# A change to a kernel

A Trainium2 kernel in raw Bass. Each change is traced through the code before it is run; then its result is given, and at the end why.

## The inputs

From the reference program:

~~~python
kernel_name = 'mk_hybrid_d1_jaxref_r4_aa5c6a'
~~~

The reference program's inputs, by name, type and shape:

~~~text
L0_attn_a_x: float32 [4, 1024, 256]
L0_attn_a_M_init: float32 [256, 256]
L0_attn_a_eta_w: float32 [256]
L0_attn_a_eta_b: float32 [1]
L0_attn_a_alpha_w: float32 [256]
L0_attn_a_alpha_b: float32 [1]
L0_attn_a_gate_w: float32 [256]
L0_attn_a_gate_b: float32 [1]
L0_attn_a_vg_w1: float32 [256, 256]
L0_attn_a_vg_w2: float32 [256, 256]
L0_attn_b_Wqkv: float32 [768, 256]
L0_attn_b_bqkv: float32 [768]
L0_attn_b_Wo: float32 [256, 256]
L0_attn_b_bo: float32 [256]
L0_ffn_gate_w: float32 [8, 256]
L0_ffn_w_gate: float32 [8, 256, 352]
L0_ffn_w_up: float32 [8, 256, 352]
L0_ffn_w_down: float32 [8, 352, 256]
L0_ffn_sw_gate: float32 [256, 352]
L0_ffn_sw_up: float32 [256, 352]
L0_ffn_sw_down: float32 [352, 256]
L0_ffn_shared_gate_w: float32 [1, 256]
~~~

## The kernel

This version passes the check below. Parts that the changes do not touch are left out, as marked.

~~~python
import concourse.bass as bass
from concourse import mybir
from contextlib import ExitStack
F32 = mybir.dt.float32
I32 = mybir.dt.int32
U32 = mybir.dt.uint32
BF16 = mybir.dt.bfloat16
ALU = mybir.AluOpType
ACT = mybir.ActivationFunctionType
AX = mybir.AxisListType
P = 128
B, S, D = 4, 1024, 256
TOKENS = B * S
NT = TOKENS // P
KD = D // P
E, TOPK, I = 8, 2, 352
SHARED = E
IP = -(-I // P) * P
KI = IP // P
NBT = (TOKENS * TOPK) // P + E
NB = NBT - 1
# ... lines 22 to 28 stand in the diff
GU = 2 * I
NS = NT + NB
EPS = 1e-5
# ... lines 32 to 37 left out
def ffn_phase(nc, tag, X, stats, ident, ones, work, W, weights_loaded, xn_d, ys, out=None):
# ... lines 39 to 41 left out
    with ctx:
        sb = lambda n, s, d=F32: ctx.enter_context(nc.sbuf_tensor(f"{tag}_{n}", s, d))
        sem = lambda n: new_semaphore(nc, sems, f"{tag}_{n}")
# ... lines 45 to 51 stand in the diff
        got = [work[:, NT - (g + 1) * GS * TOPK:NT - g * GS * TOPK, :].rearrange("p (t k) d -> p t k d", k=TOPK) for g in range(GOT)]
        rows = iter(range(-(-(2 * D + SRC * XW) // D), NT))
        row = lambda: work[:, next(rows), :]
# ... lines 55 to 57 left out
        yb = [row() for u in range(2)]
        mv = sb("mv", [P, NT, 2])
        rstd = sb("rstd", [P, NT])
        eps = sb("eps", [P, 1])
# ... lines 62 to 67 stand in the diff
        iotab = sb("iotab", [1, NBT])
        one256 = sb("one256", [P, NT * E])
        choices = lambda: row().rearrange("p (t e) -> p t e", e=E)
        eq = choices()
        pk = [choices() for k in range(TOPK)]
# ... lines 73 to 76 left out
        cw = sb("cw", [P, NT, XW - D])
        pick = sb("pick", [P, NBT, TOPK]); y_weight = sb("y_weight", [P, NBT])
        sg = sb("sg", [P, NT])
        both = choices()
# ... lines 81 to 94 left out
        tile1 = sb("tile1", [P, CH], BF16)
        lane = sb("lane", [P, 1])
        dump = sb("dump", [P, NBT])
# ... lines 98 to 103 stand in the diff
        bex = sb("bex", [1, NBT])
# ... lines 105 to 111 stand in the diff
        var_done = sem("var_done"); std_done = sem("std_done"); rstd_ready = sem("rstd_ready")
# ... lines 113 to 119 stand in the diff
        T_done = sem("T_done"); srcT_ready = sem("srcT_ready")
        g_done = sem("g_done"); u_done = sem("u_done"); silu_done = sem("silu_done")
        hid_ready = sem("hid_ready"); hT_done = sem("hT_done"); hidT_ready = sem("hidT_ready")
        d_done = sem("d_done"); d_used = sem("d_used")
        y_ready = sem("y_ready")
# ... lines 125 to 131 stand in the diff
        LAST = NA + NB
        kind = lambda n: "shared" if n < NA else "routed" if n < LAST else "late"
        UNROLL = {"shared": 2, "routed": SRC, "late": 2}
        runs = []
        n = 0
        while n < NS:
            k, width = kind(n), UNROLL[kind(n)]
            like = n
            while NA <= n < LAST and like + 2 < NS and kind(n - 3) == kind(like + 2) == k:
                like += 1
            times = (like - n) // width
# ... lines 143 to 154 stand in the diff
        @block.sync
        def _(sp):
            for n in range(LOOK):
                sp.wait_ge(src_ready, n + 1)
# ... lines 159 to 170 stand in the diff
                sp.dma_start(got[place_of(g)[0]][:, :, :, :], results[:, g * GS:(g + 1) * GS, :, :]
# ... lines 172 to 180 stand in the diff
            if out is not None:
                for g in FOURS:
                    if g in POOLS:
                        sp.wait_ge(by_pool, POOLS.index(g) + 1)
                    else:
                        sp.wait_ge(by_dve, DVES.index(g) + 1)
                        sp.wait_ge(d_used, (g + 1) * GS)
                    sp.dma_start(out[:, g * GS:(g + 1) * GS, :], X[:, g * GS:(g + 1) * GS, :]).then_inc(out_stored, 16)
                sp.wait_ge(out_stored, 16 * len(FOURS))
        @block.gpsimd
        def _(pool):
# ... lines 192 to 204 left out
            nc.gpsimd.iota(dump[:, :], [[P, NBT]], base=TOPK * (TOKENS + 1), channel_multiplier=1,
                           allow_small_or_imprecise_dtypes=True).then_inc(consts_done, 1)
            def fetch(j):
                u = j % SRC
# ... lines 209 to 214 stand in the diff
                ).then_inc(src_loaded[u], 16)
            def send(j):
                pool.wait_ge(y_ready, j + 1)
                pool.sem_inc(due, 1)
                nc.gpsimd.indirect_dma_start(
# ... lines 220 to 231 stand in the diff
                    fetch(j + AHEAD)
                send(j)
            for done, g in enumerate(POOLS):
# ... lines 235 to 239 left out
                pool.wait_ge(d_used, t + GS)
                nc.gpsimd.tensor_tensor(X[:, t:t + GS, :], X[:, t:t + GS, :], at[:, :, 0, :], ALU.add).then_inc(by_pool, 1)
# ... lines 242 to 244 left out
        def _(act):
            nc.scalar.preload_act_table(ACT.Sqrt)
            act.wait_ge(var_done, 1)
            nc.scalar.activation(rstd[:, :], mv[:, :, 1], ACT.Sqrt, bias=eps[:, :]).then_inc(std_done, 1)
# ... lines 249 to 255 stand in the diff
            def gates_out():
                act.wait_ge(lg_ready, 1)
                nc.scalar.activation(half_gate[:, LOOK:], lg[:, LOOK:, E], ACT.Tanh, scale=0.5).then_inc(sg_all, 1)
            def source_out(n, u):
                act.wait_ge(T_done, n + 1)
                nc.scalar.copy(srcT[u][:, :, :].rearrange("p k t -> p (k t)"), psT[:, 0:D]).then_inc(srcT_ready, 1)
# ... lines 262 to 264 left out
            def hidden_out(n, u):
                act.wait_ge(hT_done, n + 1)
                nc.scalar.copy(hidT[u][:, :, :].rearrange("p k t -> p (k t)"), psH[:, 0:IP]).then_inc(hidT_ready, 1)
# ... lines 268 to 270 left out
            def y_out(n, s, sent=None):
                act.wait_ge(d_done, n + 1)
                if sent is not None:
                    act.wait_ge(y_sent[(s - 2) % SRC], sent)
                nc.scalar.activation(yb[s % 2][:, :], psD[:, 0:D], ACT.Copy, scale=y_weight[:, bass.ds(n - NA, 1)]).then_inc(y_ready, 1)
            def choice_weights():
                act.wait_ge(chosen, 2)
                nc.scalar.activation(half_gap[:, :], gap[:, :], ACT.Tanh, scale=0.5).then_inc(cw_done, 1)
# ... lines 279 to 298 stand in the diff
                    choice_weights()
                before = here - 1
                if NA <= before and (k == "routed" or before < LAST):
                    j = before - NA
                    y_out(n - 1, j % SRC, None if j < 2 else i * 16 + ((j - 2) // SRC + 1) * 16)
# ... lines 304 to 313 left out
        def _(dve):
# ... lines 315 to 317 left out
            nc.vector.memset(cw[:, :, :], 0.0)
            for t in range(NT):
                nc.vector.bn_aggr(mv[:, t, :], stats[:, t, :])
            dve.drain().then_inc(var_done, 1)
            dve.wait_ge(std_done, 1)
# ... lines 323 to 335 stand in the diff
                dve.drain()
            def gates_of_rest():
                dve.wait_ge(sg_all, 1)
                nc.vector.tensor_scalar(sg[:, LOOK:], half_gate[:, LOOK:], 0.5, 0.5, ALU.mult, ALU.add)
                dve.drain()
            def choose_first():
# ... lines 342 to 344 left out
                dve.drain().then_inc(lg_ready, 1)
                choose(0)
                gates_of_rest()
            def choice_weights():
# ... lines 349 to 351 left out
                last.then_inc(cw_ready, 1)
# ... lines 353 to 431 left out
            def slots():
                dve.wait_ge(inv_done, CH // PIECE)
# ... lines 434 to 448 left out
            def block_experts():
                nc.vector.tensor_tensor(ble[:, :, :], bend[0:1, None, :].to_broadcast([1, NBT, E]),
                                        iotab[:, :, None].to_broadcast([1, NBT, E]), ALU.is_le)
                dve.drain()
                nc.vector.tensor_reduce(bex[:, :], ble[:, :, :], AX.X, ALU.add)
                dve.drain()
# ... lines 455 to 461 stand in the diff
                if routed is not None:
                    weight_of(n, routed)
                dve.wait_ge(silu_done, n + 1)
                nc.vector.tensor_tensor(hid[u][:, 0:I], silu[u][:, :], psU[u][:, 0:I], ALU.mult).then_inc(hid_ready, 1)
            def add_shared(n, u, t):
                dve.wait_ge(d_done, n + 1)
                nc.vector.scalar_tensor_tensor(X[:, t, :], psD[:, 0:D], sg[:, bass.ds(t, 1)], X[:, t, :],
                                               ALU.mult, ALU.add).then_inc(d_used, 1)
            def combine(g, shared_added):
                u, before = place_of(g)
                at, t = got[u], g * GS
                dve.wait_ge(got_loaded[u], 16 * (before + 1))
                nc.vector.tensor_tensor(at[:, :, 0, :], at[:, :, 0, :], at[:, :, 1, :], ALU.add)
                dve.drain()
                dve.wait_ge(d_used, shared_added)
                nc.vector.tensor_tensor(X[:, t:t + GS, :], X[:, t:t + GS, :], at[:, :, 0, :], ALU.add).then_inc(by_dve, 1)
                dve.wait_ge(by_dve, DVES.index(g) + 1)
                dve.sem_inc(got_used[u], 1)
            def row_stats(t):
# ... lines 481 to 510 stand in the diff
                i = n - LOOK - 4
                if i == 0:
                    choice_weights()
                step(n, n, 0, "shared", finding.get(n, (lambda: one_hots(i)) if 0 <= i < CH // PIECE else None))
            for n0, times, k in runs:
# ... lines 516 to 522 left out
            def stats_of(first, end):
                if out is None:
                    if first // GS in POOLS:
                        dve.wait_ge(by_pool, POOLS.index(first // GS) + 1)
                    for t in range(first, end):
                        row_stats(t)
            for n in range(LAST, NS):
                t = n - NB
                step(n, n, 0, "late")
# ... lines 532 to 569 stand in the diff
                    last = nc.tensor.matmul(psL[:, x * (E + 1):(x + 1) * (E + 1)], extra_T[x % 2][:, k, :],
                                            W["gate_up"][:, k, (E + 1) * GU:], start=(k == 0), stop=(k == KD - 1))
                if x == EX - 1:
                    last.then_inc(l_lg, 1)
# ... lines 574 to 578 left out
            def inverse(i):
                pe.wait_ge(inv_ready, i + 1)
                pe.wait_ge(lane_done, i + 1)
                for c in range(PIECE):
                    last = nc.tensor.matmul(psI, hot_p[i % 2][:, c, :], hot_id[i % 2][:, c, :, :].rearrange("p a j -> p (a j)"),
                                            start=(i == 0 and c == 0), stop=(i == CH // PIECE - 1 and c == PIECE - 1))
# ... lines 585 to 601 stand in the diff
                if isinstance(n, int) and 2 <= n < LOOK + 2:
                    pe.wait_ge(sg_done, n - 1)
                shared = isinstance(e, int) and e == SHARED
                look = isinstance(n, int) and n < LOOK
                for half, (bank, done) in enumerate(((psG, g_done), (psU, u_done))):
                    first = I * (1 - half) if shared else I * half
                    width = I + E + 1 if look and half == 0 else I
                    for k in range(KD):
                        last = nc.tensor.matmul(bank[u][:, 0:width], srcT[u][:, k, :],
# ... lines 611 to 620 stand in the diff
                    pe.wait_ge(hidT_ready, n)
                for k in range(KI):
                    last = nc.tensor.transpose(psH[:, k * P:(k + 1) * P], hid[u][:, k * P:(k + 1) * P], ident[:, :])
                last.then_inc(hT_done, 1)
            def down(n, u, e, before):
# ... lines 626 to 631 stand in the diff
                    pe.wait_ge(d_used, n - NB)
                for k in range(KI):
                    last = nc.tensor.matmul(psD[:, 0:D], hidT[u][:, k, :], W["down"][:, k, e, :],
                                            start=(k == 0), stop=(k == KI - 1))
                last.then_inc(d_done, 1)
            def expert(n, k):
# ... lines 638 to 660 stand in the diff
                    ranks()
                next_e = expert(n + 1, kind(here + 1)) if more else None
                if here and before_e is None:
# ... lines 664 to 673 stand in the diff
            for n0, times, k in runs:
                if n0 == NA:
# ... lines 676 to 689 left out
HALVES = P // CHUNK
# ... lines 691 to 693 left out
def memory_phase(nc, tag, X, x_loaded, stats, ident, ones, work, m0T, w1T, w2T, weights_loaded, rates_w, rates_b, gate_w, gate_b, later_loads):
# ... lines 695 to 697 left out
    with ctx:
        sb = lambda n, s, d=F32: ctx.enter_context(nc.sbuf_tensor(f"{tag}_{n}", s, d))
        sem = lambda n: new_semaphore(nc, sems, f"{tag}_{n}")
# ... lines 701 to 716 left out
        half = sb("half", [P, HALVES])
# ... lines 718 to 735 left out
        ps = [ctx.enter_context(nc.psum_tensor(f"{tag}_ps{i}", [P, 512], F32)) for i in range(8)]
        psO = [ps[0:2], ps[2:4]]; psU = ps[4:6]; psE = ps[6]; psF = ps[7]
        psT, psM, psG, psK = ps[0:2], ps[2], ps[5:7], ps[7]
# ... lines 739 to 742 left out
        n_ready = sem("n_ready"); T_done = sem("T_done"); xT_ready = sem("xT_ready"); mean_done = sem("mean_done")
# ... lines 744 to 783 left out
        def _(act):
            nc.scalar.preload_act_table(ACT.Sqrt)
            def scales(b):
                tiles = slice(b * TB, (b + 1) * TB)
                act.wait_ge(var_done, b + 1)
                nc.scalar.activation(rstd[:, tiles], mv[:, tiles, 1], ACT.Sqrt, bias=eps[:, :]).then_inc(std_done, 1)
                act.wait_ge(ss_done, b + 1)
                nc.scalar.sqrt(nrm[:, tiles], ss[:, tiles]).then_inc(nrm_done, 1)
            def chunks_out(b, cc, u):
                act.wait_ge(T_done, cc * 2 + (b * TB + u + 1))
# ... lines 794 to 821 left out
            def step(tq, v, first=False):
# ... lines 823 to 834 left out
                nc.scalar.copy(Erow[0:ROWS, :], psE[0:ROWS, D:2 * D]).then_inc(Erow_ready, 1)
# ... lines 836 to 841 left out
        def _(dve):
# ... lines 843 to 869 left out
            def normalise(t, u):
                nc.vector.tensor_scalar(xn[u][:, :], X[:, t, :], mv[:, t, 0:1], rstd[:, bass.ds(t, 1)],
                                        ALU.subtract, ALU.mult).then_inc(n_ready, 1)
# ... lines 873 to 918 left out
            with dve.Fori(0, NC // 2) as tt:
                for u in range(2):
# ... lines 921 to 924 left out
                    nc.vector.tensor_reduce(ea[:, t, :], sig[u][:, :, 0:CHUNK], AX.X, ALU.add).then_inc(ea_ready, 1)
# ... lines 926 to 947 left out
            def step(tq, v, no_result, first=False):
# ... lines 949 to 964 left out
                for j in range(KD):
                    dve.wait_ge(h_ready, t * KD + (j + 1))
                    nc.vector.tensor_reduce(hs[:, j, :], h[q][:, j, :, c, :], AX.X, ALU.add).then_inc(hs_ready, 1)
# ... lines 968 to 1012 left out
            def result(tq, v, i):
                t = pair_tile(tq, v, i)
                dve.wait_ge(f_done, tq * 8 + (v - 2) * 2 + (i + 1))
                nc.vector.tensor_tensor(X[:, t, :], X[:, t, :], psF[:, 0:D], ALU.add).then_inc(f_used, 1)
# ... lines 1017 to 1026 left out
        def _(pe):
            def rows_in(t, u, first=False):
                pe.wait_ge(n_ready, t + 1)
                if not first:
                    pe.wait_ge(xT_ready, t - 1)
                for k in range(KD):
                    last = nc.tensor.transpose(psT[u][:, k * P:(k + 1) * P], xn[u][:, k * P:(k + 1) * P], ident[:, :])
                last.then_inc(T_done, 1)
                for k in range(KD):
                    last = nc.tensor.matmul(psM[:, bass.ds((t + k * NT) * 4, 4)], xn[u][:, k * P:(k + 1) * P],
                                            mean_w[:, t, :], start=True, stop=True)
                last.then_inc(mean_done, 1)
# ... lines 1039 to 1151 left out
NG = HEADS // GROUP
CT = 4
CW = CT * P
NCH = TOKENS // CW
QT = S // P
HALF = 512
PARTS = 3
PART_RUNS = [(0, PARTS, 0, 0), (3, 2, 0, 1), (5, 1, 0, 2)]
# ... lines 1160 to 1164 left out
SLOTS = 2 * QT
# ... lines 1166 to 1171 left out
class HandedOn:
    def __init__(self, sb, sem):
# ... lines 1174 to 1181 left out
        self.loaded = [sem(f"loaded{g}") for g in range(NG)]
# ... lines 1183 to 1195 left out
def load_one(sp, a, b, g, n, qk_d, v_d):
# ... lines 1197 to 1200 left out
    row, count, q_part, k_part = PART_RUNS[i]
    part = (q_part, k_part)[w]
    dst = (a.qs, a.ks)[w][g]
    sp.dma_start(dst[row * HD:(row + count) * HD, :, :].rearrange("p r t -> p (r t)"),
                 qk_d[w, b, g, part:part + count, :, :, :].rearrange("s d r t -> (s d) (r t)")).then_inc(a.loaded[g], 16)
# ... lines 1206 to 1210 left out
        last = nc.tensor.matmul(out[j:j + 32, :], stationary[:, j:j + 32], moving, start=True, stop=True,
                                tile_position=(0, j), skip_group_check=True)
# ... lines 1213 to 1237 left out
        last = nc.tensor.matmul(bank[0:GROUP * 3, q * P:(q + 1) * P],
                                a.mx3[:, v * (QT // 2) + q, :, :].rearrange("p r c -> p (r c)"),
                                identb[:, :], start=True, stop=True)
    last.then_inc(a.mxT_done, 1)
def maxima_out(nc, act, a, bank, b, g, v):
    act.wait_ge(a.mxT_done, before(b, g, 2) + (v + 1))
    nc.scalar.copy(a.mxT[g % 2][:, v * HALF:(v + 1) * HALF], bank[0:GROUP * 3, :]).then_inc(a.mxT_ready, 1)
# ... lines 1245 to 1254 left out
        sem = lambda n: new_semaphore(nc, sems, f"{tag}_{n}")
# ... lines 1256 to 1258 left out
def qkv_phase(nc, tag, X, stats, ident, identb, wqk, wv, bqk, bv, weights_loaded, a, qk_d, v_d):
# ... lines 1260 to 1262 left out
    with ctx:
        sb = lambda n, s, d=F32: ctx.enter_context(nc.sbuf_tensor(f"{tag}_{n}", s, d))
        sem = lambda n: new_semaphore(nc, sems, f"{tag}_{n}")
        xn = [sb(f"xn{j}", [P, D]) for j in range(CT)]
        xT = [sb(f"xT{u}", [P, KD, CW]) for u in range(2)]
        mv = sb("mv", [P, NT, 2]); rstd = sb("rstd", [P, NT]); eps = sb("eps", [P, 1])
        NM = 2 * KD
# ... lines 1270 to 1272 left out
        ps = [ctx.enter_context(nc.psum_tensor(f"{tag}_ps{i}", [P, 512], F32)) for i in range(6)]
        psT, psQ, psV = ps[0:2], ps[2:4], ps[4:6]
        psS = ctx.enter_context(nc.psum_tensor(f"{tag}_psS", [P, 2, HALF], F32))
        var_done = sem("var_done"); std_done = sem("std_done")
        n_ready = sem("n_ready"); T_done = sem("T_done"); xT_ready = sem("xT_ready")
# ... lines 1278 to 1283 left out
        BESIDE, MAX_AT = 3, NM + CT
# ... lines 1285 to 1291 left out
        def _(sp):
            for c in range(NCH):
                u = c % 2
                b, half = divmod(c, NCH // B)
# ... lines 1296 to 1301 left out
                for j in range(CT):
                    sp.wait_ge(v_ready, c * CT + j + 1)
                    sp.dma_start(v_d[b, :, half * CT + j, :], vt[u][j][:, :, :].rearrange("p h c -> p (h c)")).then_inc(v_stored[u], 16)
# ... lines 1305 to 1333 left out
        def _(act):
            nc.scalar.preload_act_table(ACT.Sqrt)
            act.wait_ge(var_done, 1)
            nc.scalar.activation(rstd[:, :], mv[:, :, 1], ACT.Sqrt, bias=eps[:, :]).then_inc(std_done, 1)
            def rows_out(c):
                act.wait_ge(T_done, c + 1)
# ... lines 1340 to 1346 left out
            def middle(c, m):
                act.wait_ge(rest_ready, c * NM + m + 1)
                nc.scalar.copy(parts[c % 2][m][:, 1, :], rest[m][:, :]).then_inc(mid_ready, 1)
# ... lines 1350 to 1365 left out
        def _(dve):
# ... lines 1367 to 1387 left out
            for c in range(NCH):
                u = c % 2
                if c + 1 < NCH:
                    dve.wait_ge(T_done, c + 1)
# ... lines 1392 to 1408 left out
        def _(pe):
            def rows_in(c):
                pe.wait_ge(n_ready, c * CT + CT)
                if c:
                    pe.wait_ge(xT_ready, c)
                for k in range(KD):
                    for j in range(CT):
                        last = nc.tensor.transpose(psT[k][:, j * P:(j + 1) * P], xn[j][:, k * P:(k + 1) * P], ident[:, :])
                last.then_inc(T_done, 1)
            def maxima(c, i):
                for g, v in early_maxima(c, i):
                    if v == 0:
                        pe.wait_ge(a.loaded[g], 16 * (LOADS - 1))
# ... lines 1422 to 1452 left out
    first = (s + LEAD) % SLOTS * SHARE
# ... lines 1454 to 1460 left out
def units_before(b, g, s):
    uses = lambda g, s: len(taken_along(b, g, s)[2]) + (s in SUMS_T)
    here = sum(uses(gg, x) for gg in range(g) for x in range(SLOTS)) + sum(uses(g, x) for x in range(s))
# ... lines 1464 to 1471 left out
def scores_phase(nc, tag, X, ident, identb, bo, a, qk_d, v_d, O):
# ... lines 1473 to 1475 left out
    with ctx:
        sb = lambda n, s, d=F32: ctx.enter_context(nc.sbuf_tensor(f"{tag}_{n}", s, d))
        sem = lambda n: new_semaphore(nc, sems, f"{tag}_{n}")
        qs, ks, va, loaded, v_loaded = a.qs, a.ks, a.va, a.loaded, a.v_loaded
# ... lines 1480 to 1520 left out
        def _(act):
# ... lines 1522 to 1529 left out
            def sums_out(b, g, h):
                act.wait_ge(pv_done, before(b, g, 2 * SLOTS) + 2 * (h + 1) * QT)
                nc.scalar.copy(osb[h][:, :], psO[:, :]).then_inc(o_ready, 1)
# ... lines 1533 to 1552 left out
        def _(dve):
# ... lines 1554 to 1564 left out
            def slots(b, g, which, first=False):
                for s in which:
                    use, bank = units_before(b, g, s)
                    nb, ng, which_max = taken_along(b, g, s)
                    for v in which_max:
                        dve.wait_ge(s_done, use + 1)
                        maximum_reduction(nc, a, psS[bank], ng, v).then_inc(s_used, 1)
                        use, bank = use + 1, 1 - bank
# ... lines 1573 to 1585 left out
            use, bank = units_before(B - 1, NG - 1, SLOTS)
            divide(B - 1, NG - 1, 1, use, bank)
        @block.tensor
        def _(pe):
# ... lines 1590 to 1599 left out
            def scores(b, g, s, r, first=False):
                half, kt = divmod(s, QT)
                bank = bank_of_exps(b, g, exps_of(b, g).index((s, r)), first)
                by_columns(nc, bank[:, :], ks[g][0:MROWS, r, kt * P:(kt + 1) * P],
                           qs[g][0:MROWS, r, half * HALF:(half + 1) * HALF]).then_inc(e_done, 1)
            def sums(b, g, s, part, first=False):
                half, kt = divmod(s, QT)
# ... lines 1607 to 1610 left out
                if kt == 0 and part == 0 and not first:
                    pe.wait_ge(o_ready, before(b, g, 2) + half)
# ... lines 1613 to 1618 left out
            def unit(b, g, s, ng, v, use, bank, first=False):
                if not (first and use < 2):
                    pe.wait_ge(s_used, use - 1)
                maximum_products(nc, a, psS[bank], ng, v).then_inc(s_done, 1)
# ... lines 1623 to 1628 left out
            def slots(b, g, which, first=False, last=False):
                nb, ng = following(b, g)
                pb, pg = (b, g - 1) if g else (b - 1, NG - 1)
                for s in which:
                    use, bank = units_before(b, g, s)
# ... lines 1634 to 1643 left out
                    for part in range(2):
                        scores(b, g, s, 2 * part, first and s == 0)
                        for v in units[part:part + 1]:
                            unit(b, g, s, mg, v, use, bank, first)
                            use, bank = use + 1, 1 - bank
# ... lines 1649 to 1670 left out
            use, bank = units_before(B - 1, NG - 1, SLOTS)
            sums_T(B - 1, NG - 1, 1, use, bank)
def out_projection_phase(nc, tag, X, stats, ident, wo, weights_loaded, O):
# ... lines 1674 to 1676 left out
    with ctx:
        sb = lambda n, s, d=F32: ctx.enter_context(nc.sbuf_tensor(f"{tag}_{n}", s, d))
        sem = lambda n: new_semaphore(nc, sems, f"{tag}_{n}")
        o = [sb(f"o{u}", [P, D]) for u in range(4)]
        oT = [sb(f"oT{u}", [P, KD, P]) for u in range(2)]
        psT = [ctx.enter_context(nc.psum_tensor(f"{tag}_psT{u}", [P, 512], F32)) for u in range(2)]
# ... lines 1683 to 1735 left out
def memory_moe_attention_moe_kernel(nc, x, m0T, w1T, w2T, rates_w, rates_b, gate_w, gate_b,
                                    gate_up, down_a, down_b, wqk, wv, wo, bqk, bv, bo, out):
    ctx = ExitStack()
    with ctx:
        def alloc(where, name, shape, dtype=F32):
            return where.enter_context(nc.sbuf_tensor(name, shape, dtype))
        X = alloc(ctx, "X", [P, NT, D])
        stats = alloc(ctx, "stats", [P, NT, 6])
        ident = alloc(ctx, "ident", [P, P]); identb = alloc(ctx, "identb", [P, P], BF16)
# ... lines 1745 to 1753 left out
        sem = lambda n: ctx.enter_context(nc.semaphore(n))
# ... lines 1755 to 1822 left out
def kernel(**inputs):
# ... lines 1824 to 1835 left out
    routed = np.concatenate([moe("w_gate"), moe("w_up")], axis=2).transpose(1, 0, 2).reshape(D, E * GU)
    router = np.concatenate([moe("gate_w"), moe("shared_gate_w")]).T
    gate_up = np.concatenate([routed, moe("sw_up"), moe("sw_gate"), router], axis=1)
    down = experts("down")
# ... lines 1840 to 1845 left out
        "gate_up": tiles(gate_up),
# ... lines 1847 to 1863 left out
~~~

## The check

Each version is built for the chip and then run in the instruction-level simulator with its race detector on. The run must end, and the outputs must be finite and agree with the reference within bounds. A version can fail by a data race, a semaphore race, a deadlock, NaN or inf, wrong values, a read of memory that it has not written, or a refusal by the build. The simulator fills memory that was never written with NaN and refuses most reads of bytes that still belong to an earlier tile.

## Change 1, to the kernel above

~~~diff
--- before.py
+++ after.py
@@ -22,7 +22,7 @@
 XW = D + 16
 SRC = 6
 AHEAD = 4
-LOOK = 8
+LOOK = 4
 BESIDE = (TOKENS // P - LOOK) // LOOK
 NA = LOOK + 16
 PIECE = 8
@@ -45,7 +45,7 @@
         GS = 4
         flat = work[:, :, :].rearrange("p t d -> p (t d)")
         GOT = 3
-        SRCL = 4
+        SRCL = 5
         srcT = [flat[:, u * D:(u + 1) * D].rearrange("p (k t) -> p k t", k=KD) for u in range(2)]
         src = [flat[:, 2 * D + u * XW:2 * D + (u + 1) * XW] for u in range(SRC)]
         assert 2 * D + SRCL * XW <= (NT - GOT * GS * TOPK) * D
@@ -62,6 +62,7 @@
         lg = sb("lg", [P, NT, E + 1])
         EX = NT - LOOK
         extra_T = [row().rearrange("p (k t) -> p k t", k=KD) for u in range(2)]
+        extra_src = [row() for u in range(BESIDE)]
         half_gate = sb("half_gate", [P, NT]); half_gap = sb("half_gap", [P, NT])
         iota8 = sb("iota8", [P, E])
         upper = sb("upper", [P, P])
@@ -98,6 +99,9 @@
         hot_p = [sb(f"hot_p{u}", [P, PIECE, P], BF16) for u in range(2)]
         hot_j = sb("hot_j", [P, PIECE, NBT], BF16)
         hot_id = [sb(f"hot_id{u}", [P, PIECE, 2, NBT], BF16) for u in range(2)]
+        late_src = src[:SRCL] + [hot[:, :, :].rearrange("p c j -> p (c j)")[:, h * 2 * D:(h + 1) * 2 * D].bitcast(F32)
+                                 for hot in hot_p for h in range(PIECE * P // (2 * D))]
+        LATES = len(late_src)
         place = sb("place", [P, NBT]); empty = sb("empty", [P, NBT]); row_of = sb("row_of", [P, NBT])
         slots_i = sb("slots_i", [P, NBT, 2], I32)
         ble = sb("ble", [1, NBT, E])
@@ -105,7 +109,8 @@
         bexi = sb("bexi", [1, NBT], I32)
         ps = [ctx.enter_context(nc.psum_tensor(f"{tag}_ps{i}", [P, 512], F32)) for i in range(8)]
         psT, psH, psG, psU, psD = ps[0], ps[1], ps[2:4], ps[4:6], ps[6]
-        psL = ps[7]
+        psX = (ps[7], psT)
+        psL = psD[:, D:2 * D]
         psR = (ps[7][:, 0:NT * E], ps[7][:, NT * E:2 * NT * E])
         psI = ps[7][:, 0:2 * NBT]
         consts_done = sem("consts_done"); ones_set = sem("ones_set")
@@ -113,7 +118,9 @@
         x_src = sem("x_src"); x_T = sem("x_T"); x_srcT = sem("x_srcT"); l_lg = sem("l_lg"); lg_ready = sem("lg_ready")
         sg_done = sem("sg_done"); sg_all = sem("sg_all"); chosen = sem("chosen"); rank_done = sem("rank_done"); cw_done = sem("cw_done")
         bex_done = sem("bex_done"); slots_ready = sem("slots_ready"); inv_ready = sem("inv_ready"); inv_done = sem("inv_done")
-        xn_stored = [sem(f"xn_stored{u}") for u in range(SRC)]
+        xn_stored = [sem(f"xn_stored{u}") for u in range(2)]
+        x_stored = [sem(f"x_stored{u}") for u in range(BESIDE)]
+        early_loaded = [sem(f"early_loaded{u}") for u in range(SRC - 2)]
         due = sem("due")
         src_ready = sem("src_ready")
         src_loaded = [sem(f"src_loaded{u}") for u in range(SRC)]
@@ -125,7 +132,7 @@
         y_sent = [sem(f"y_sent{u}") for u in range(SRC)]
         cw_ready = sem("cw_ready"); cw_stored = sem("cw_stored")
         hot_ready = sem("hot_ready"); lane_done = sem("lane_done")
-        late_loaded = [sem(f"late_loaded{u}") for u in range(SRCL)]
+        late_loaded = [sem(f"late_loaded{u}") for u in range(LATES)]
         got_loaded = [sem(f"got_loaded{g}") for g in range(GOT)]
         got_used = [sem(f"got_used{g}") for g in range(GOT)]
         by_pool = sem("by_pool"); pool_half = sem("pool_half"); by_dve = sem("by_dve"); out_stored = sem("out_stored")
@@ -143,12 +150,13 @@
             runs.append((n, times, k))
             n += max(times * width, 1)
         tile = lambda n, k: n if k == "shared" else n - NB
-        buffer = lambda n0, u, k: (n0 + u) % 2 if k == "shared" else (n0 - NA + u) % SRC if k == "routed" else (n0 - LAST + u) % SRCL
+        ring = lambda n: 2 + (n - LOOK) % (SRC - 2)
+        buffer = lambda n: (src[n % 2] if n < LOOK else src[ring(n)] if n < NA else src[(n - NA) % SRC] if n < LAST else late_src[(n - LAST) % LATES])
         sent_by = lambda u: 16 * len(range(u, NB, SRC))
         FOUND = LOOK + 4 + CH // PIECE + 1
         results = ys[0:TOPK * TOKENS, :].rearrange("(p t k) d -> p t k d", t=NT, k=TOPK)
-        FOURS = (0, 1, 6, 3, 2, 7, 4, 5)
-        POOLS, DVES = (1, 3, 4, 5), (0, 6, 2, 7)
+        FOURS = (0, 1, 2, 5, 3, 6, 4, 7)
+        POOLS, DVES = (1, 3), (0, 2, 5, 6, 4, 7)
         place_of = lambda g: (FOURS.index(g) % GOT, FOURS.index(g) // GOT)
         kept = xn_d.rearrange("(p t) d -> p t d", t=NT)
         block = ctx.enter_context(nc.Block())
@@ -159,12 +167,19 @@
                 sp.dma_start(kept[:, n, 0:D], src[n % 2][:, 0:D]).then_inc(xn_stored[n % 2], 16)
                 for x in range(n * BESIDE, (n + 1) * BESIDE):
                     sp.wait_ge(x_src, x + 1)
-                    sp.dma_start(kept[:, LOOK + x, 0:D], src[2 + x % 4][:, 0:D]).then_inc(xn_stored[2 + x % 4], 16)
-            sp.wait_ge(cw_ready, 1)
-            sp.dma_start(kept[:, :, D:XW], cw[:, :, :]).then_inc(cw_stored, 16)
-            for l in range(SRCL):
-                sp.wait_ge(hid_ready, NA + (NB - 1 - l) // SRC * SRC + l + 1)
-                sp.dma_start(src[l][:, 0:D], kept[:, NA + l, 0:D]).then_inc(late_loaded[l], 16)
+                    sp.dma_start(kept[:, LOOK + x, 0:D], extra_src[x % BESIDE]).then_inc(x_stored[x % BESIDE], 16)
+            for n in range(LOOK, NA):
+                x = n - LOOK
+                sp.wait_ge(x_stored[x % BESIDE], 16 * (x // BESIDE + 1))
+                if n >= LOOK + SRC - 2:
+                    sp.wait_ge(T_done, n - (SRC - 2) + 1)
+                sp.dma_start(src[ring(n)][:, 0:D], kept[:, n, 0:D]).then_inc(early_loaded[ring(n) - 2], 16)
+                if n == LOOK + 9:
+                    sp.wait_ge(cw_ready, 1)
+                    sp.dma_start(kept[:, :, D:XW], cw[:, :, :]).then_inc(cw_stored, 16)
+            for l in [*range(SRCL, LATES), *range(SRCL)]:
+                sp.wait_ge(hid_ready, NA + 1 if l >= SRCL else NA + (NB - 1 - l) // SRC * SRC + l + 1)
+                sp.dma_start(late_src[l][:, 0:D], kept[:, NA + l, 0:D]).then_inc(late_loaded[l], 16)
             for u in range(SRC):
                 sp.wait_ge(y_sent[u], sent_by(u))
             def rows_of(g):
@@ -172,9 +187,9 @@
                              ).then_inc(got_loaded[place_of(g)[0]], 16)
             for g in FOURS[:GOT]:
                 rows_of(g)
-            for l in range(SRCL, NT - NA):
-                sp.wait_ge(hid_ready, LAST + l - SRCL + 1)
-                sp.dma_start(src[l % SRCL][:, 0:D], kept[:, NA + l, 0:D]).then_inc(late_loaded[l % SRCL], 16)
+            for l in range(LATES, NT - NA):
+                sp.wait_ge(T_done, LAST + l - LATES + 1)
+                sp.dma_start(late_src[l % LATES][:, 0:D], kept[:, NA + l, 0:D]).then_inc(late_loaded[l % LATES], 16)
             for g in FOURS[GOT:]:
                 sp.wait_ge(got_used[place_of(g)[0]], place_of(g)[1])
                 rows_of(g)
@@ -209,6 +224,8 @@
                 if j >= SRC:
                     pool.wait_ge(y_sent[u], j // SRC * 16)
                     pool.sem_inc(due, 1)
+                elif j >= 2:
+                    pool.wait_ge(T_done, max(n for n in range(LOOK, NA) if ring(n) == j) + 1)
                 nc.gpsimd.indirect_dma_start(
                     out=src[u][:, :], out_offset=None, in_=xn_d,
                     in_offset=bass.IndirectOffsetOnAxis(ap=slots_i[:, j, 0:1].bitcast(U32), axis=0)
@@ -220,12 +237,12 @@
                     out=ys, out_offset=bass.IndirectOffsetOnAxis(ap=slots_i[:, j, 1:2].bitcast(U32), axis=0),
                     in_=yb[j % 2][:, :], in_offset=None).then_inc(y_sent[j % SRC], 16)
             pool.wait_ge(slots_ready, 1)
-            for u in range(SRC):
-                pool.wait_ge(xn_stored[u], 16 * (LOOK // 2 if u < 2 else EX // 4))
+            for u in range(2):
+                pool.wait_ge(xn_stored[u], 16 * (LOOK // 2))
+            for u in range(BESIDE):
+                pool.wait_ge(x_stored[u], 16 * (EX // BESIDE))
             pool.wait_ge(cw_stored, 16)
             for j in range(AHEAD):
-                if j < 2:
-                    pool.wait_ge(T_done, NA - 1 + j)
                 fetch(j)
             for j in range(NB):
                 if j + AHEAD < NB:
@@ -249,7 +266,7 @@
             nc.scalar.preload_act_table(ACT.Silu)
             def extra_out(x):
                 act.wait_ge(x_T, x + 1)
-                nc.scalar.copy(extra_T[x % 2][:, :, :].rearrange("p k t -> p (k t)"), psT[:, 0:D]).then_inc(x_srcT, 1)
+                nc.scalar.copy(extra_T[x % 2][:, :, :].rearrange("p k t -> p (k t)"), psX[x % BESIDE % 2][:, 0:D]).then_inc(x_srcT, 1)
             def logits_out(n, u):
                 nc.scalar.copy(lg[:, n, :], psG[u][:, I:I + E + 1])
                 nc.scalar.activation(half_gate[:, n:n + 1], psG[u][:, I + E:I + E + 1], ACT.Tanh, scale=0.5).then_inc(sg_done, 1)
@@ -279,20 +296,21 @@
             def step(n, n0, u, k, i=0):
                 here = n0 + u
                 look = k == "shared" and n < LOOK
+                if look:
+                    extra_out(n * BESIDE)
                 if here:
                     hidden_out(n - 1, (here - 1) % 2)
                 if look:
-                    extra_out(n * BESIDE)
+                    extra_out(n * BESIDE + 1)
                 if 0 <= here - LOOK - 6 < CH // PIECE:
                     lanes(here - LOOK - 6)
                 silu_step(n, (n0 + u) % 2)
                 if look:
                     logits_out(n, n % 2)
-                    extra_out(n * BESIDE + 1)
+                    for x in range(n * BESIDE + 2, (n + 1) * BESIDE):
+                        extra_out(x)
                 if n0 + u + 1 < NS:
                     source_out(n + 1, (n0 + u + 1) % 2)
-                if look:
-                    extra_out(n * BESIDE + 2)
                 if here == LOOK + 1:
                     gates_out()
                 if here == LOOK + 3:
@@ -323,13 +341,16 @@
             nc.vector.reciprocal(rstd[:, :], rstd[:, :])
             dve.drain().then_inc(rstd_ready, 1)
             def normalise(u, t):
-                return nc.vector.tensor_scalar(src[u][:, 0:D], X[:, t, :], mv[:, t, 0:1], rstd[:, bass.ds(t, 1)],
+                return nc.vector.tensor_scalar(u[:, 0:D], X[:, t, :], mv[:, t, 0:1], rstd[:, bass.ds(t, 1)],
                                                ALU.subtract, ALU.mult)
             def extra(x):
-                if x >= 4:
-                    dve.wait_ge(x_T, x - 3)
-                    dve.wait_ge(xn_stored[2 + x % 4], x // 4 * 16)
-                normalise(2 + x % 4, LOOK + x).then_inc(x_src, 1)
+                if x >= BESIDE:
+                    dve.wait_ge(x_T, x - BESIDE + 1)
+                    dve.wait_ge(x_stored[x % BESIDE], x // BESIDE * 16)
+                normalise(extra_src[x % BESIDE], LOOK + x).then_inc(x_src, 1)
+            def extras(n, some):
+                for i in some:
+                    extra(n * BESIDE + i)
             def gate_of(n):
                 dve.wait_ge(sg_done, n + 1)
                 nc.vector.tensor_scalar(sg[:, n:n + 1], half_gate[:, n:n + 1], 0.5, 0.5, ALU.mult, ALU.add)
@@ -455,7 +476,7 @@
                 nc.vector.tensor_scalar(bexi[:, :], bex[:, :], float(E - 1), None, ALU.min).then_inc(bex_done, 1)
             def weight_of(n, u):
                 mine = pick[:, bass.ds(n - NA, 1), :].rearrange("p a k -> p (a k)")
-                nc.vector.scalar_tensor_tensor(mine, src[u][:, D:D + TOPK], 1.0, mine, ALU.mult, ALU.mult,
+                nc.vector.scalar_tensor_tensor(mine, u[:, D:D + TOPK], 1.0, mine, ALU.mult, ALU.mult,
                                                accum_out=y_weight[:, bass.ds(n - NA, 1)])
             def hidden(n, u, routed=None):
                 dve.wait_ge(u_done, n + 1)
@@ -481,30 +502,33 @@
                 nc.vector.bn_stats(stats[:, t, :], X[:, t, :])
             def source(n, u, t):
                 dve.wait_ge(T_done, n - 1)
-                if isinstance(n, int) and 2 <= n < LOOK + 2:
-                    dve.wait_ge(xn_stored[u], n // 2 * 16)
-                normalise(u, t).then_inc(src_ready, 1)
+                dve.wait_ge(xn_stored[u], n // 2 * 16)
+                normalise(src[u], t).then_inc(src_ready, 1)
             def step(n, n0, u, k, between=None):
                 ahead, here = n0 + u + 2, n0 + u
-                if kind(ahead) == "shared":
+                if ahead < LOOK:
                     source(n + 2, here % 2, n + 2)
                 if k == "shared" and n < LOOK:
                     gate_of(n)
-                if k == "shared" and n < LOOK:
-                    for x in range(n * BESIDE + 4, min(n * BESIDE + 4 + BESIDE, EX)):
-                        extra(x)
+                if k == "shared" and n + 2 < LOOK:
+                    extras(n + 2, range(4))
                 if here + 1 < NS:
-                    hidden(n + 1, (here + 1) % 2, buffer(here + 1, 0, "routed") if kind(here + 1) == "routed" else None)
+                    hidden(n + 1, (here + 1) % 2, buffer(here + 1) if kind(here + 1) == "routed" else None)
+                if k == "shared" and n + 2 < LOOK:
+                    extras(n + 2, range(4, BESIDE))
                 if between is not None:
                     between()
                 if k == "shared":
                     add_shared(n, here % 2, n)
-            normalise(0, 0).then_inc(src_ready, 1)
+            normalise(src[0], 0).then_inc(src_ready, 1)
             extra(0)
-            normalise(1, 1).then_inc(src_ready, 1)
-            for x in range(1, 4):
+            extra(1)
+            normalise(src[1], 1).then_inc(src_ready, 1)
+            for x in range(2, BESIDE):
                 extra(x)
+            extras(1, range(4))
             hidden(0, 0)
+            extras(1, range(4, BESIDE))
             finding = {LOOK: choose_first, LOOK + 1: lambda: choose(1), LOOK + 2: counts, LOOK + 3: positions,
                        FOUND - 1: block_experts, FOUND: slots}
             for n in range(NA):
@@ -532,38 +556,43 @@
                 add_shared(n, n % 2, t)
                 if t - NA == 2:
                     combine(0, t + 1)
+                elif t - NA == 3:
                     stats_of(0, 4)
-                elif t - NA == 3:
+                    combine(2, t + 1)
+                elif t - NA == 4:
+                    stats_of(4, 12)
+                elif t - NA == 5:
+                    combine(5, t + 1)
+                elif t - NA == 6:
+                    stats_of(20, 24)
                     combine(6, t + 1)
-                    stats_of(4, 8)
-                elif t - NA == 4:
+                elif t - NA == 7:
+                    stats_of(12, 16)
+                elif t - NA == 8:
                     stats_of(24, 28)
-                    combine(2, t + 1)
-                elif t - NA == 5:
-                    stats_of(8, 12)
+                    combine(4, t + 1)
+                elif t - NA == 9:
+                    stats_of(16, 20)
+                elif t - NA == 10:
                     combine(7, t + 1)
-                elif t - NA == 6:
-                    stats_of(12, 16)
-                    stats_of(28, 30)
-                elif t - NA == 7:
-                    stats_of(16, 20)
+                elif t - NA == 11:
+                    stats_of(28, 31)
             dve.wait_ge(d_used, NT)
-            stats_of(30, NT)
-            stats_of(20, 24)
+            stats_of(31, NT)
         @block.tensor
         def _(pe):
             def transpose_rows(bank, u):
                 for k in range(KD):
-                    last = nc.tensor.transpose(bank[:, k * P:(k + 1) * P], src[u][:, k * P:(k + 1) * P], ident[:, :])
+                    last = nc.tensor.transpose(bank[:, k * P:(k + 1) * P], u[:, k * P:(k + 1) * P], ident[:, :])
                 return last
             def extra_in(x):
                 pe.wait_ge(x_src, x + 1)
                 n, i = divmod(x, BESIDE)
-                if x:
-                    pe.wait_ge(x_srcT, x)
-                if x == 0 or i == BESIDE - 1:
-                    pe.wait_ge(srcT_ready, 1 if x == 0 else n + 2)
-                transpose_rows(psT, 2 + x % 4).then_inc(x_T, 1)
+                if i == 1:
+                    pe.wait_ge(srcT_ready, n + 1)
+                elif x:
+                    pe.wait_ge(x_srcT, x if i == 0 else x - 1)
+                transpose_rows(psX[i % 2], extra_src[i]).then_inc(x_T, 1)
             def extra_logits(x):
                 pe.wait_ge(x_srcT, x + 1)
                 for k in range(KD):
@@ -585,17 +614,19 @@
                 last.then_inc(inv_done, 1)
             def rows_in(n, b, k, loaded):
                 if k == "routed":
-                    pe.wait_ge(src_loaded[b], loaded)
+                    pe.wait_ge(src_loaded[loaded[0]], loaded[1])
                 elif k == "late":
-                    pe.wait_ge(late_loaded[b], 16 * ((n - LAST) // SRCL + 1))
+                    pe.wait_ge(late_loaded[(n - LAST) % LATES], 16 * ((n - LAST) // LATES + 1))
+                elif n < LOOK:
+                    pe.wait_ge(src_ready, n + 1)
                 else:
-                    pe.wait_ge(src_ready, n + 1)
+                    pe.wait_ge(early_loaded[ring(n) - 2], 16 * ((n - LOOK) // (SRC - 2) + 1))
                 if not (isinstance(n, int) and n == 0):
                     pe.wait_ge(srcT_ready, n)
                 if isinstance(n, int) and 0 < n <= LOOK:
-                    pe.wait_ge(x_srcT, (n - 1) * BESIDE + 2)
+                    pe.wait_ge(x_srcT, n * BESIDE - 1)
                 transpose_rows(psT, b).then_inc(T_done, 1)
-            def gate_up(n, u, e):
+            def gate_up(n, u, e, under_gate=None):
                 pe.wait_ge(srcT_ready, n + 1)
                 if not (isinstance(n, int) and n < 2):
                     pe.wait_ge(hid_ready, n - 1)
@@ -611,10 +642,8 @@
                                                 W["gate_up"][:, k, bass.ds(e * GU + first, width)],
                                                 start=(k == 0), stop=(k == KD - 1))
                     last.then_inc(done, 1)
-                    if look:
-                        extra_logits(n * BESIDE + half)
-                        if half == 0:
-                            extra_in(n * BESIDE + 1)
+                    if half == 0 and under_gate is not None:
+                        under_gate()
             def hidden_T(n, u):
                 pe.wait_ge(hid_ready, n + 1)
                 if not (isinstance(n, int) and n == 0):
@@ -626,6 +655,8 @@
                 pe.wait_ge(hidT_ready, n + 1)
                 if before == "shared":
                     pe.wait_ge(d_used, n)
+                    if n == LOOK:
+                        pe.wait_ge(lg_ready, 1)
                 elif before == "routed":
                     pe.wait_ge(y_ready, n - NA)
                 elif before == "late":
@@ -638,23 +669,47 @@
                 if k != "routed":
                     return SHARED
                 return pe.value_load(bexi[0:1, bass.ds(n - NA, 1)], min_val=0, max_val=E - 1)
+            def look_step(n, here, here_e):
+                first = n * BESIDE
+                extra_in(first + 1)
+                def under_gate():
+                    extra_logits(first)
+                    extra_in(first + 2)
+                    extra_logits(first + 1)
+                    extra_in(first + 3)
+                gate_up(n, here % 2, here_e, under_gate)
+                extra_logits(first + 2)
+                extra_in(first + 4)
+                extra_logits(first + 3)
+                extra_in(first + 5)
+                extra_logits(first + 4)
+                extra_in(first + 6)
+                extra_logits(first + 5)
+                if here:
+                    down(n - 1, (here - 1) % 2, SHARED, "shared" if here >= 2 else None)
+                rows_in(n + 1, buffer(here + 1), "shared", None)
             def step(n, n0, u, k, i=0, known=None, more=False):
                 here = n0 + u
                 here_e, before_e = known if known is not None else (expert(n, k), None)
+                if here < LOOK:
+                    extra_in(n * BESIDE)
                 if here:
                     hidden_T(n - 1, (here - 1) % 2)
                 if 0 < here <= LOOK:
+                    if here >= 2:
+                        pe.wait_ge(d_used, here - 1)
                     extra_logits(n * BESIDE - 1)
                 if here < LOOK:
-                    extra_in(n * BESIDE)
+                    look_step(n, here, here_e)
+                    return None, here_e
                 gate_up(n, here % 2, here_e)
                 if here + 1 < NS:
                     nk = kind(here + 1)
                     loaded = None
                     if nk == "routed":
                         j = here + 1 - NA
-                        loaded = i * 16 + (j // SRC + 1) * 16
-                    rows_in(n + 1, buffer(here + 1, 0, nk), nk, loaded)
+                        loaded = (j % SRC, i * 16 + (j // SRC + 1) * 16)
+                    rows_in(n + 1, buffer(here + 1), nk, loaded)
                 if LOOK + 6 <= here < LOOK + 6 + CH // PIECE:
                     inverse(here - LOOK - 6)
                 if here == LOOK + 3:
@@ -664,10 +719,8 @@
                     before_e = expert(n - 1, kind(here - 1))
                 if here:
                     down(n - 1, (here - 1) % 2, before_e, kind(here - 2) if here >= 2 else None)
-                if here < LOOK:
-                    extra_in(n * BESIDE + 2)
                 return next_e, here_e
-            rows_in(0, 0, "shared", None)
+            rows_in(0, src[0], "shared", None)
             pe.wait_ge(weights_loaded[0], weights_loaded[1])
             known = None
             looped = [n0 for n0, times, k in runs if times]
~~~

### Trace

1. The hunks in order:
- LOOK goes 8→4, so BESIDE=7, NA=20, EX=28, LAST=91. NB=71 and NS=103 stay.
- SRCL goes 4→5.
- Seven `extra_src` rows of `work` are added.
- `late_src` adds fp32 views of `hot_p`, so LATES=5+4=9.
- `psX=(ps[7], psT)`, and `psL` becomes the upper half of `psD` (ps[6]).
- Semaphores: `xn_stored` shrinks to 2; `x_stored`[7], `early_loaded`[4] and `late_loaded`[9] are set.
- `ring`, `buffer`, FOURS, POOLS and DVES change.
- SP reloads tiles 4..19 from DRAM and reorders the late loads.
- Pool gets new fetch waits.
- ACT's extras, DVE's extras and combines, and PE's `look_step` are reordered.

2. Space. `2 * D + SRCL * XW` = 512+1360 = 1872 ≤ 2048, so the assert holds. Rows run from ceil(2144/256)=9 to 31, which is 23 rows. The printed users are yb 2, extra_T 2, extra_src 7, eq 1, pk 2, both 1 = 15, leaving 8 for users in omitted lines. The rest of that count is not printed. `psL` needs 28*9=252 of 256 columns. Each `hot_p` has 1024 bf16 per partition: two slices of 512 bf16, each 256 fp32, starting on 1024-byte multiples.

3. Does `psL` beside `psD` break an accumulation? By the Trainium skill's PSUM page, `first_mm` clears the bits of the whole bank, not its data. Each extra's two matmuls (k=0,1) are adjacent on PE, and so are the three of `down`. No group is open when another starts, so finished values stay.

4. Does a PE write to ps[6] meet a DVE read of it? That page makes this a collision whatever the columns.
- Step n (n≥2) waits `pe.wait_ge(d_used, here - 1)` before `extra_logits(7n-1)`. Downs issued by then are 0..n-2, exactly n-1 of them, so every reader has finished. The next write that creates a reader is `down(n-1)`, after `extra_logits(first + 5)`.
- Step 4 waits d_used 3 before logits 27; downs 0..2 exist.
- `down(3)` in step 4 against DVE's read of `psL` in `choose_first`: DVE runs `add_shared(3)`, which waits d_done 4, in its step 3 before `choose_first` in step 4.
- `down(4)` waits `lg_ready`, raised after that read and a drain.

5. Banks for extras. With i = x%7, even i uses ps[7] and odd i uses psT.
- i=0, x=7: waits x_srcT 7, so extra 6 (ps[7]) is read out.
- i=1: waits srcT_ready n+1, so the tile's psT is read out.
- i=2..6: waits x_srcT x-1, so extra x-2 in the same bank is out.
- `rows_in(n+1)` waits x_srcT 7(n+1)-1, covering i=5, the last on psT.

ACT's `psX[x % BESIDE % 2]` agrees. `extra_T[x%2]`: `extra_in(x)` always follows `extra_logits(x-2)`; for instance in(7) follows logits(5) and in(8) follows logits(6). PE matmuls complete in order, so x_T covers the reuse.

6. Does the new order lock up? In step n ACT does extra 7n, hidden n-1, extra 7n+1, silu, logits, extras 7n+2..7n+6, source n+1. Under the gate PE needs x_srcT at most 7n+2, all before silu. After the up half it needs up to 7n+6, and ACT can go on because g_done was raised earlier. On DVE, extras 7..10 need x_T 1..4, reached before up(0); `hidden(0)` follows; extras 11..13 need x_T 5..7, reached afterwards. The middle trip behaves alike: extras 14..17 need x_T 8..11, 18..20 need 12..14 after `hidden(1)`. In the last, 25..27 need x_T 19..21 from PE step 2, whose d_used 1 came from DVE step 0. No cycle appears.

7. `extra_src` reuse: x waits x_T x-6 and `x_stored` at x//7*16. For x=21 that is 48, the stores of 0, 7 and 14. A store of x is issued only after x_src, hence after the previous one on that semaphore reached its full count. Increments do not mix.

8. Early reload. Tile 4 uses `src[2]`, not yet used in the phase, and waits x_stored[0]≥16. Tile 8 reuses it and waits T_done 5, tile 4's transpose. Tile 19 waits T_done 16, tile 15's. PE waits 16*((n-4)//4+1): 16 for tile 4, 32 for tile 8, 64 for tile 19. The `cw_ready` wait inside tile 13 is met by DVE's `choice_weights` at step 8, so tiles 14..19 are not starved.

9. Pool lost the T_done waits for j<2. Does gather 0 overwrite `src[0]` still being transposed? `slots_ready` follows `inv_done`, which PE raises in step 17, long after the transposes of tiles 2 and 3; their stores are covered by xn_stored 32. For j=2..5 the maxima of ring are 16..19, so T_done 17..20 is waited.

10. Late loads. Views 5..8 in `hot_p` wait hid_ready 21. Inverses run in steps 10..17 on PE; `hidden(20)` waits u_done 21, after them. Who wrote kept tiles 25..28 (x=21..24), which SP itself never waits for at 64? hid_ready 21 follows gather 0, and Pool waited every `x_stored` at 64 before it. For l=0..4 the last routed use is j=66..70, with hid_ready 87..91. Steps 100..102 (tiles 29..31) reuse views 0..2 after T_done 92..94. `late_loaded` indices agree. The got buffers start at 2048, clear of `src[0..4]`.

11. Combines. Calls 0,2,5,6,4,7 match DVES. Places: 0,5,4 in got 0; 1,3,7 in got 1; 2,6 in got 2. SP's got_used waits (1,1,1,2,2) are met in FOURS order. At t=26, `combine(6)` touches tile 27 before its shared add. Is its source spoiled? Sources were normalised in the look steps, addition can come in either order, and by_dve is waited before the later add. `combine(7)` at t=30 and tile 31 are alike; stats for 31 wait d_used 32. Stats ranges 0-4, 4-12, 20-24, 12-16, 24-28, 16-20, 28-31, 31 cover all tiles, each after its combine or by_pool.

12. Routed loops start at n=23 with 11 trips of 6; `buffer(here+1)` and `(j % SRC, ...)` keep the former residues. `n == LOOK` is reached only with Python integers.

13. The riskiest new access is `psL` inside psD's bank, closed by `pe.wait_ge(d_used, here - 1)` and `pe.wait_ge(lg_ready, 1)`. The row count and the widening bitcast rest partly on lines not printed. The forecast is a pass.

Verdict before the run: it passes the check (chance of passing: 77 in 100).

### Result

The version passed the check. It also gave the right result on a Trainium2 chip.

## Why change 1 passed

A near version failed with a data race:

~~~text
PsumBankConflict: PSUM bank conflict (core 0): DVE READ(moe1_ps6) and the earlier PE WRITE(moe1_ps6) both use PSUM bank 6, partitions 0-31, and nothing orders them: the earlier instruction is PE instruction #638 and engine DVE is only synchronized with PE instructions through #632.
Prior Instruction I-4782 :  PE Matmult out=[dt.float32@moe1_ps6_set+364:[[512, 128], [1, 9]]] in=[dt.float32@W_gate_up1_set+12681:[[12690, 128], [1, 9]], dt.float32@work_set+2944:[[8192, 128], [1, 128]]] start_tensor_calc=False stop_tensor_calc=True tile_size=(128, 128) tile_position=(0, 0) 
[cut]
~~~

From that version to this one (the hunks that bear on the fault; 3 others are left out):

~~~diff
--- before.py
+++ after.py
@@ -650,4 +656,6 @@
                 if before == "shared":
                     pe.wait_ge(d_used, n)
+                    if n == LOOK:
+                        pe.wait_ge(lg_ready, 1)
                 elif before == "routed":
                     pe.wait_ge(y_ready, n - NA)
@@ -675,9 +683,9 @@
                 extra_logits(first + 3)
                 extra_in(first + 5)
-                if here:
-                    down(n - 1, (here - 1) % 2, SHARED, "shared" if here >= 2 else None)
                 extra_logits(first + 4)
                 extra_in(first + 6)
                 extra_logits(first + 5)
+                if here:
+                    down(n - 1, (here - 1) % 2, SHARED, "shared" if here >= 2 else None)
                 rows_in(n + 1, buffer(here + 1), "shared", None)
             def step(n, n0, u, k, i=0, known=None, more=False):
@@ -689,4 +697,6 @@
                     hidden_T(n - 1, (here - 1) % 2)
                 if 0 < here <= LOOK:
+                    if here >= 2:
+                        pe.wait_ge(d_used, here - 1)
                     extra_logits(n * BESIDE - 1)
                 if here < LOOK:
~~~

It could most easily break in ps[6]. `psL = psD[:, D:2 * D]` puts PE's router logits in the bank DVE reads as `psD[:, 0:D]`. The deciding rule, from the Trainium skill's PSUM page and enforced by the message: two engines need ordering per bank and quadrant, even on disjoint columns.

The message's write starts at column 364 = 256 + 12*9, so it is extra 12, the `extra_logits(first + 5)` of look step 1, with stop set. In the near version `down(0)` stood before `extra_logits(first + 4)`. After its last matmul come two logits matmuls, two transposes and two logits matmuls, the last of which is the write: six instructions, matching #632 to #638. The DVE read is therefore likely `add_shared(0)`, which waits only for `d_done` 1.

The second hunk shown moves `down` after `extra_logits(first + 5)`, so `d_done` covers those writes. The third adds `pe.wait_ge(d_used, here - 1)` before `extra_logits(n * BESIDE - 1)`, so the next logits wait until DVE has read the bank. The first adds `pe.wait_ge(lg_ready, 1)`, which holds `down(4)` until DVE has signalled after taking the logits. Versions that lack only the first or only the third of these hunks were not run.

The trace in hindsight. Step 4 decided it: it treated ps[6] as shared whatever the columns, counted n-1 downs before step n, and closed both directions with `d_used`, the place of `down`, and `lg_ready`.



Step 4's read of `psL` lies in left-out lines of `choose_first`. Step 2's row total, step 9's last inverse (the value of CH) and step 10's other users of `hot_p` also rest on lines not printed. The passing run settles the row space, the bitcast views and the absence of a lock-up for the simulator; the chip run separately gave the right result.

To carry over. When a change places one engine's output in the unused columns of a PSUM bank that another engine reads, count every write and read of the whole bank in issue order and find a wait in each direction, since disjoint columns do not separate them.
